# A change to a kernel

A Trainium2 kernel in raw Bass. Each change is traced through the code before it is run; then its result is given, and at the end why.

## The inputs

From the reference program:

~~~python
kernel_name = 'mk_vit_tower_postln_d2_tok_img1024_r4_d6d796'
~~~

The reference program's inputs, by name, type and shape:

~~~text
x: float32 [16, 96, 96, 3]
L0_tok_W_proj: float32 [256, 768]
L0_tok_b_proj: float32 [256]
L0_tok_pos_emb: float32 [36, 256]
L0_attn_Wq: float32 [256, 256]
L0_attn_Wk: float32 [64, 256]
L0_attn_Wv: float32 [64, 256]
L0_attn_W1: float32 [1024, 256]
L0_attn_W2: float32 [256, 1024]
L0_ffn_fast_b: float32 [16, 16]
L0_ffn_w_fc: float32 [1024, 256]
L0_ffn_w_proj: float32 [256, 1024]
L0_ffn_u: float32 [1024, 16]
L0_ffn_v: float32 [16, 256]
L0_ffn_gate: float32 []
L1_attn_Wqkv: float32 [256, 768]
L1_attn_Wout: float32 [256, 256]
L1_ffn_ln_w: float32 [256]
L1_ffn_ln_b: float32 [256]
L1_ffn_router_w: float32 [256, 8]
L1_ffn_gate_w: float32 [8, 256, 512]
L1_ffn_up_w: float32 [8, 256, 512]
L1_ffn_down_w: float32 [8, 512, 256]
L1_ffn_sh_gate: float32 [256, 512]
L1_ffn_sh_up: float32 [256, 512]
L1_ffn_sh_down: float32 [512, 256]
~~~

## The kernel

This version passes the check below. Parts that the changes do not touch are left out, as marked.

~~~python
from contextlib import ExitStack
import numpy as np
import concourse.bass as bass
from concourse import mybir
ALU = mybir.AluOpType
ACT = mybir.ActivationFunctionType
F32 = mybir.dt.float32
F32R = mybir.dt.float32r
BF16 = mybir.dt.bfloat16
I32 = mybir.dt.int32
AX = mybir.AxisListType
P = 128
IMAGES = 16
SEQ = 36
TOK = IMAGES * SEQ
HALF = TOK // 2
PAD = 608
D = 256
DC = D // P
PATCH = 768
PC = PATCH // P
HID = 1024
HC = HID // P
HD = 16
KVW = 4 * HD
RANK = 16
TILE = 96
NT = TOK // TILE
# ... lines 29 to 32 left out
EW = 2 * DC * INNER + IC * D
# ... lines 34 to 38 left out
SETS = 4
# ... lines 40 to 42 left out
ROW = D + 1
# ... lines 44 to 51 left out
def program(nc, patches, w_patch, patch_bias, pos, qkv0, w1, w2, w_fc, w_proj, u, v, fast_b, gate, qkv1, w_out,
            ln_w, ln_b, ln_w_row, ln_b_row, router, experts, shared, consts, out):
    ctx = ExitStack()
    with ctx:
        def sb(name, shape, dt=F32):
            return ctx.enter_context(nc.sbuf_tensor(name, shape, dt))
        def sem(name):
            return ctx.enter_context(nc.semaphore(name))
# ... lines 60 to 81 left out
        fcT = sb("fcT", [P, DC, HID], F32R)
        w2_sb = nc.alloc_sbuf_tensor_at("w2_sb", [P, HC, D], F32, offset=next_place())
        projT = sb("projT", [P, HC, D], F32R)
        x_hi = rounded_at("x_hi", ex_base, 3 * EW, [DC, TOK])
        x_lo = rounded_at("x_lo", ex_base, 3 * EW + DC * TOK, [DC, TOK])
        t4 = rounded_at("t4", ex_base, 3 * EW + 2 * DC * TOK, [TOK])
        r_lo = rounded_at("r_lo", ex_base, 6 * EW, [HC, TOK])
        uT = rounded_at("uT", ex_base, 2 * EW + DC * HID, [HID])
        qkv1_sb = sb("qkv1_sb", [P, DC, 3 * D])
        wo_sb = sb("wo_sb", [P, DC, D])
        hT = sb("hT", [P, DC, PAD])
        BIG = HC * TOK
        r_hi = rounded_at("r_hi", next_place(), 0, [HC, TOK])
# ... lines 95 to 98 left out
        late = sb("late", [P, 4096])
        osb = late[:, 1536:2560].rearrange("p (n r d) -> p n r d", n=2, r=2)
        pflat = late[:, 2560:2560 + 32 * SEQ + 32]
        pT = pflat[:, 0:32 * SEQ].rearrange("p (t q i) -> p t q i", t=16, q=2)
        soft = sb("soft", [P, 2, 32, 64])
        oT = sb("oT", [P, DC, TOK])
        xT = sb("xT", [P, DC, TOK])
        tm = sb("tm", [P, NT, D])
        cst = sb("cst", [P, CONSTS])
        small = sb("small", [P, 512])
        _s = [0]
        def sm(n):
            a = _s[0]
            _s[0] += n
            return small[:, a:a + n]
        pbias = sb("pbias", [P, DC])
        pos_sb = sb("pos_sb", [P, DC, SEQ])
        u_sb = sb("u_sb", [P, HC, RANK])
        v_sb = sb("v_sb", [P, DC, RANK])
# ... lines 118 to 124 stand in the diff
        lnw = sb("lnw", [P, DC])
        lnb = sb("lnb", [P, DC])
        router_sb = sb("router_sb", [P, DC, EXPERTS])
        def const(name):
            a, n = CONST[name]
            return cst[:, a:a + n]
        ident, ones = const("ident"), const("ones")
        fc_scale, proj_scale = sm(HC), sm(DC)
        fc_half, fc_nhalf, proj_half, proj_nhalf = sm(HC), sm(HC), sm(DC), sm(DC)
        fc_rs = sm(HC)
        smax, srec = sm(32), sm(32)
        stats_all, mv_all, veps_all, rstd_all = sm(6 * NT), sm(2 * NT), sm(NT), sm(NT)
        stats, mv, veps, rstd = stats_all[:, 0:6 * TH], mv_all[:, 0:2 * TH], veps_all[:, 0:TH], rstd_all[:, 0:TH]
        veps2 = sm(TH)
        mhalf, rstd2 = sm(NT), sm(TH)
        raws = [xT[:, :, :].rearrange("p a b -> p (a b)"), late[:, 0:4 * HALF]]
        swp = tm[:, :, :].rearrange("p a b -> p (a b)")[:, 0:4 * HALF]
        below = late[:, 0:HID]
        xn = late[:, 0:NT * D].rearrange("p (a b) -> p a b", a=NT)
        xe = late[:, NT * D:NT * D + NT * ROW].rearrange("p (a b) -> p a b", a=NT)
        yt = late[:, NT * D:2 * NT * D].rearrange("p (a b) -> p a b", a=NT)
        empty = late[:, NT * D + NT * ROW:NT * D + NT * ROW + ROW]
# ... lines 147 to 165 left out
        ps = ctx.enter_context(nc.psum_tensor("ps", [P, 8, 512], F32))
        def bank(i):
            return ps[:, i, :]
# ... lines 169 to 175 left out
        h_ready = sem("h_ready")
# ... lines 177 to 194 left out
        up_done = sem("up_done")
        up_act = sem("up_act")
        relu_ready = sem("relu_ready")
        hi_ready = sem("hi_ready")
        sq_ready = sem("sq_ready")
        x_hi_ready = sem("x_hi_ready")
        x_lo_ready = sem("x_lo_ready")
        t_hi_ready = sem("t_hi_ready")
        t_lo_ready = sem("t_lo_ready")
        u_zero = sem("u_zero")
        fb_ready = sem("fb_ready")
        fb_zero = sem("fb_zero")
        mid_ready = sem("mid_ready")
        down_done = sem("down_done")
        x_ready = sem("x_ready")
        tm_done = sem("tm_done")
        rstd2_ready = sem("rstd2_ready")
        xn_ready = sem("xn_ready")
        var_ready = sem("var_ready")
        rstd_ready = sem("rstd_ready")
        tm_ready = sem("tm_ready")
        fm_done = sem("fm_done")
        tern_ready = sem("tern_ready")
        consts_set = sem("consts_set")
# ... lines 219 to 226 stand in the diff
        mask_ready = sem("mask_ready")
        sh_act = sem("sh_act")
        route_done = sem("route_done")
        score_t = sem("score_t")
        pos_ready = sem("pos_ready")
        xe_ready = sem("xe_ready")
        zero_ready = sem("zero_ready")
        slots_zero = sem("slots_zero")
        scattered = sem("scattered")
        slot_ld = [sem(f"slot_ld{s}") for s in range(SLOTS)]
        xs_done, xs_out = sem("xs_done"), sem("xs_out")
        gu_done, th_done, mids_ready = sem("gu_done"), sem("th_done"), sem("mids_ready")
        gated = sem("gated")
        hmT_done, hmT_out = sem("hmT_done"), sem("hmT_out")
        y_done, y_out = sem("y_done"), sem("y_out")
        y_st = [sem(f"y_st{i}") for i in range(2)]
        y_back = [sem(f"y_back{h}") for h in range(2)]
        half_set = sem("half_set")
# ... lines 245 to 269 left out
        def cols(H):
            return slice(H * HALF, (H + 1) * HALF)
        block = ctx.enter_context(nc.Block())
        def keys(H):
            return raws[H][:, 2 * HALF:4 * HALF].rearrange("p (c t) -> p c t", c=DC)
# ... lines 275 to 287 left out
        def h_at(stage, H):
            return 4 * stage + 2 * H + 2
        @block.sync
        def _(sp):
            def half_images(H):
                for j in range(3):
                    sp.dma_start(pat_sb[:, 2 * j:2 * j + 2, cols(H)],
                                 patches[2 * j:2 * j + 2, :, cols(H)].rearrange("k p t -> p k t")
# ... lines 296 to 301 left out
            for dst, src in ((u_sb[:], u), (v_sb[:], v), (fb_sb[:], fast_b),
# ... lines 303 to 326 left out
            for H in range(2):
                sp.dma_start(yt[0:TILE, TH * H:TH * H + TH, :],
                             routed[H * HALF:(H + 1) * HALF, :].rearrange("(t p) d -> p t d", p=TILE)
                             ).then_inc(y_back[H], 16)
            for H in range(2):
                sp.wait_ge(fin_ready, H + 1)
                sp.dma_start(out[H * HALF:(H + 1) * HALF, :].rearrange("(t p) d -> p t d", p=TILE),
# ... lines 334 to 336 left out
        def _(pool):
            nc.gpsimd.memset(hT[:, :, TOK:PAD], 0.0).then_inc(pads_zero, 1)
# ... lines 339 to 353 left out
            def rsqrt(n):
                pool.wait_ge(var_ready, n + 1)
                if n:
                    pool.wait_ge(tm_ready, n)
# ... lines 358 to 360 left out
            nc.gpsimd.memset(fb4[:, :, :], 0.0).then_inc(fb_zero, 1)
            pool.wait_ge(fb_zero, 1)
            pool.wait_ge(L["small"], 16 * 7)
            nc.gpsimd.tensor_copy(fb4[:, :, 0:RANK],
                                  fb_sb[:, :].unsqueeze(1).to_broadcast([RANK, 4, RANK])).then_inc(fb_ready, 1)
# ... lines 366 to 368 left out
            for i in range(2 * HC):
                pool.wait_ge(relu_ready, i + 1)
                if i >= 4:
                    pool.wait_ge(mid_ready, 2 * HC + i - 3)
                nc.gpsimd.tensor_tensor(squares[:, i % 4, :], relus[:, i % 4, :], relus[:, i % 4, :],
                                        ALU.mult).then_inc(sq_ready, 1)
            pool.wait_ge(up_done, 4 * HC)
# ... lines 376 to 425 left out
        def _(act):
            def rope_in(layer, H):
                n = 2 * layer + H
                for i in range(4):
                    act.wait_ge(qk_done, 4 * n + i + 1)
                    nc.scalar.activation(raws[H][:, i * HALF:(i + 1) * HALF], ps[:, i, 0:HALF], ACT.Copy,
                                         scale=0.25 if i < 2 else 1.0).then_inc(raw_out, 1)
            def v_in_grouped():
                act.wait_ge(v_ones, 2)
                act.wait_ge(ring_full, ring[("v", 0, 0)] + 1)
                for q in range(2):
                    for hh in range(2):
# ... lines 438 to 440 left out
                        last = nc.scalar.activation(dst[:, :, :, hh, :],
                                                    src.unsqueeze(2).to_broadcast([SEQ, 32, 2, HD]), ACT.Copy)
                last.then_inc(ring_free, 1)
            def v_in(s):
# ... lines 445 to 447 left out
                for q in range(2):
                    for hh in range(2):
# ... lines 450 to 452 left out
                        last = nc.scalar.activation(dst, src[:, :, :, HD * hh:HD * hh + HD], ACT.Copy)
# ... lines 454 to 459 left out
            def weights_in(n):
                for r in range(4):
# ... lines 462 to 464 left out
                    src = bank(ring_bank("p", n, r)).rearrange("p (t q i) -> p t q i", t=4, q=2)[:, :, :, 0:SEQ]
                    nc.scalar.activation(pT[:, 4 * r:4 * r + 4, :, :], src, ACT.Copy).then_inc(ring_free, 1)
            def heads_out(n):
                s = n % SETS
                act.wait_ge(ring_full, ring[("o", n)] + 1)
                nc.scalar.activation(oT[:, :, s * 4 * SEQ:(s + 1) * 4 * SEQ].rearrange("p c (b i) -> p c b i", i=SEQ),
                                     bank(ring_bank("o", n)).rearrange("p (c b i) -> p c b i", c=DC, b=4)[:, :, :, 0:SEQ],
                                     ACT.Copy).then_inc(ring_free, 1)
            def keys_in(layer, H):
                act.wait_ge(k_roped, 2 * layer + H + 1)
                nc.scalar.activation(k2[:, :, 1, cols(H)], keys(H), ACT.Copy,
                                     scale=const("odd")[:, 1:2]).then_inc(k_ready2, 1)
            def first_tanh(i):
                act.wait_ge(up_done, i + 1)
                nc.scalar.activation(mid[:, i % HC, cols(i // HC)], ps[:, i % 4, 0:HALF], ACT.Tanh,
                                     scale=0.5).then_inc(up_act, 1)
            def attention(layer):
                n0 = SETS * layer
                rope_in(layer, 0)
                if layer == 0:
                    keys_in(0, 0)
                    rope_in(0, 1)
                    softmax_exp(n0)
                    v_in_grouped()
                else:
# ... lines 490 to 494 left out
                    softmax_exp(n0)
                    v_in(3)
                weights_in(n0)
                softmax_exp(n0 + 1)
                weights_in(n0 + 1)
                keys_in(layer, 1)
                heads_out(n0)
                softmax_exp(n0 + 2)
                weights_in(n0 + 2)
                heads_out(n0 + 1)
                softmax_exp(n0 + 3)
# ... lines 506 to 508 left out
                weights_in(n0 + 3)
                heads_out(n0 + 2)
# ... lines 511 to 514 left out
            for i in range(4, HC):
                first_tanh(i)
            heads_out(SETS - 1)
            for i in range(HC, 2 * HC):
                first_tanh(i)
            def ternary_out(r):
                act.wait_ge(tern_done, r + 1)
                if r < 4:
                    dst = fcT[:, r // 2, (r % 2) * 512:(r % 2) * 512 + 512]
                else:
                    dst = projT[:, 2 * (r - 4):2 * (r - 4) + 2, :].rearrange("p a b -> p (a b)")
                nc.scalar.activation(dst, bank(r % 4), ACT.Copy).then_inc(tern_out, 1)
            def x_high(H):
                for m in range(2):
                    act.wait_ge(fm_done, 2 * H + m + 1)
                    nc.scalar.activation(x_hi[:, m, cols(H)], ps[:, 4 + 2 * H + m, 0:HALF],
                                         ACT.Copy).then_inc(x_hi_ready, 1)
            for r in range(4):
                ternary_out(r)
# ... lines 534 to 558 stand in the diff
                act.wait_ge(up_done, 4 * HC + 2 * i + 1)
                nc.scalar.activation(shmid[:, i % IC, cols(i // IC)], ps[:, up_bank(i, 0), 0:HALF], ACT.Tanh,
                                     scale=0.5).then_inc(sh_act, 1)
            def experts_rows(pair):
                act.wait_ge(xe_done, pair + 1)
                for t in (2 * pair, 2 * pair + 1):
                    nc.scalar.activation(xe[0:TILE, t, 0:D], ps[0:TILE, xe_bank(t), (t % 2) * D:(t % 2) * D + D],
                                         ACT.Copy, scale=score[0:TILE, t:t + 1]).then_inc(xe_ready, 1)
            shared_tanh(0)
            shared_tanh(1)
            act.wait_ge(max_ready, 1)
            nc.scalar.activation(score[0:TILE, :], lmax[0:TILE, :], ACT.Tanh, scale=0.5).then_inc(score_t, 1)
            act.wait_ge(score_ready, 1)
            for pair in range(3):
                experts_rows(pair)
            for i in range(2, 2 * IC):
                shared_tanh(i)
            def tokens_out(s):
                act.wait_ge(xs_done, s + 1)
                if s >= 2:
                    act.wait_ge(gu_done, s - 1)
                nc.scalar.activation(xsT[:, s % 2, :, :], bank(0)[:, 0:2 * SLOT].rearrange("p (c t) -> p c t", c=DC),
                                     ACT.Copy).then_inc(xs_out, 1)
            def gate_tanh(s):
# ... lines 583 to 585 left out
                nc.scalar.activation(mids[:, s % 2, :], bank(1 + 2 * (s % 2)), ACT.Tanh, scale=0.5).then_inc(th_done, 1)
# ... lines 587 to 589 left out
            for s in range(SLOTS):
# ... lines 591 to 593 left out
                nc.scalar.activation(hmT[:, s % 2, :, :], bank(5).rearrange("p (c t) -> p c t", c=IC),
                                     ACT.Copy).then_inc(hmT_out, 1)
# ... lines 596 to 602 left out
                nc.scalar.activation(yout[:, s % 2, :], bank(6)[:, 0:D], ACT.Copy).then_inc(y_out, 1)
        @block.vector
        def _(dve):
# ... lines 606 to 611 left out
            def embedding(H, m):
                dve.wait_ge(embedded, 2 * H + m + 1)
                V.scalar_tensor_tensor(
                    hT[:, m, cols(H)].rearrange("p (b t) -> p b t", t=SEQ),
                    ps[:, 4 + 2 * H + m, 0:HALF].rearrange("p (b t) -> p b t", t=SEQ), pbias[:, m:m + 1],
                    pos_sb[:, m, :].unsqueeze(1).to_broadcast([P, 8, SEQ]), ALU.add, ALU.add).then_inc(h_ready, 1)
# ... lines 618 to 620 left out
            def ternary_scale(nat, half, nhalf, scale, name):
                dve.wait_ge(L[name], 16)
                link(V.tensor_reduce(scale, nat, AX.X, ALU.add, apply_absolute_value=True))
                link(V.tensor_scalar(scale, scale, 1.0 / nat.shape[2], 1e-5, ALU.mult, ALU.max))
                V.tensor_scalar(half, scale, 0.5, None, ALU.mult)
                link(V.tensor_scalar(nhalf, scale, -0.5, None, ALU.mult))
# ... lines 627 to 653 left out
            def rope_add(n):
# ... lines 655 to 657 left out
                k = raw[:, 2 * HALF:4 * HALF]
                V.tensor_tensor(k, k, swp[:, 2 * HALF:4 * HALF], ALU.add).then_inc(k_roped, 1)
                if n == 2:
                    dve.wait_ge(down_done, 8)
                V.tensor_tensor(qT[:, :, cols(n % 2)], raw[:, 0:2 * HALF].rearrange("p (a t) -> p a t", a=2),
                                swp[:, 0:2 * HALF].rearrange("p (a t) -> p a t", a=2), ALU.add).then_inc(roped, 1)
                dve.wait_ge(k_roped, n + 1)
            def rope_k(layer, H):
                V.tensor_scalar(k2[:, :, 0, cols(H)], keys(H), const("odd")[:, 0:1], None,
# ... lines 667 to 690 left out
            def attention(layer):
                n, n0 = 2 * layer, SETS * layer
# ... lines 693 to 702 left out
                scores_max(n0)
                rope_sin(n + 1)
                scores_max(n0 + 1)
                rope_cos(n + 1)
                scores_norm(n0)
                rope_add(n + 1)
                rope_k(layer, 1)
                scores_max(n0 + 2)
                scores_norm(n0 + 1)
                if layer == 0:
                    ternary_scale(fc_nat, fc_half, fc_nhalf, fc_scale, "fc")
                scores_max(n0 + 3)
                scores_norm(n0 + 2)
                if layer == 0:
                    for b in range(3):
                        fc_block(b)
                    first_gate(0)
                    first_gate(1)
                    fc_block(3)
                    first_gate(2)
                    first_gate(3)
# ... lines 724 to 729 stand in the diff
            def first_gate(i):
                dve.wait_ge(up_act, i + 1)
                m = mid[:, i % HC, cols(i // HC)]
                V.scalar_tensor_tensor(m, m, 1.0, ps[:, i % 4, 0:HALF], ALU.add, ALU.mult).then_inc(mid_ready, 1)
            def residual(n, H, scale=None):
                for m in range(2):
                    dve.wait_ge(down_done, 4 * n + 2 * H + m + 1)
                    s = 1.0 if scale is None else scale(m)
                    V.scalar_tensor_tensor(xT[:, m, cols(H)], ps[:, model(n, H) + m, 0:HALF], s, hT[:, m, cols(H)],
                                           ALU.mult, ALU.add).then_inc(x_ready, 1)
            def moments(src, n, twice=False):
                for t in range(TH):
                    last = V.bn_stats(stats[0:TILE, 6 * t:6 * t + 6], src(t))
                link(last)
                for t in range(TH):
                    last = V.bn_aggr(mv[0:TILE, 2 * t:2 * t + 2], stats[0:TILE, 6 * t:6 * t + 6])
                link(last)
                if twice:
# ... lines 748 to 755 left out
            def norm(n, H):
# ... lines 757 to 761 left out
                for t in range(TH):
                    last = normalize(tm[0:TILE, TH * H + t, :], rows_of(n, H, t), t)
                last.then_inc(tm_ready, 1)
            def moments_twice(H):
                dve.wait_ge(tm_done, 5 + H)
                if H:
                    dve.wait_ge(rstd2_ready, H)
                moments(lambda t: rows_of(2, H, t), 4 + H, True)
                dve.wait_ge(var_ready, 5 + H)
                if H:
                    dve.wait_ge(ratio_ready, H)
                link(V.reciprocal(veps[0:TILE, :], veps[0:TILE, :]))
                V.scalar_tensor_tensor(q4[0:TILE, :], veps2[0:TILE, :], 4.0, veps[0:TILE, :], ALU.mult,
                                       ALU.mult).then_inc(q4_ready, 1)
            def norm_twice(H):
                dve.wait_ge(o_done, 2 * SETS)
                dve.wait_ge(rstd2_ready, H + 1)
                for t in range(TH):
                    last = V.tensor_scalar(xn[0:TILE, TH * H + t, :], rows_of(2, H, t), mv[0:TILE, 2 * t:2 * t + 1],
                                           rstd2[0:TILE, t:t + 1], ALU.subtract, ALU.mult)
                last.then_inc(xn_ready, 1)
            def feature_major(n, H):
                for m in range(2):
                    dve.wait_ge(fm_done, 4 * n + 2 * H + m + 1)
                    V.tensor_copy(hT[:, m, cols(H)], ps[:, 4 + 2 * H + m, 0:HALF]).then_inc(h_ready, 1)
            def x_low(H):
                for m in range(2):
                    dve.wait_ge(x_hi_ready, 2 * H + m + 1)
                    V.tensor_tensor(x_lo[:, m, cols(H)], ps[:, 4 + 2 * H + m, 0:HALF],
                                    x_hi[:, m, cols(H)].bitcast(F32), ALU.subtract).then_inc(x_lo_ready, 1)
            def t_low(H):
# ... lines 793 to 799 stand in the diff
                dve.wait_ge(sq_ready, i + 1)
                r = (slice(None), i % HC, cols(i // HC))
                V.tensor_tensor(r_lo[r], squares[:, i % 4, :], r_hi[r].bitcast(F32),
                                ALU.subtract).then_inc(mid_ready, 1)
            attention(0)
            dve.wait_ge(L["small"], 16 * 7)
            for i in range(4, 2 * HC):
                first_gate(i)
                if i in (4, 6, 8):
                    fc_block(3 + i // 2)
            ternary_scale(proj_nat, proj_half, proj_nhalf, proj_scale, "proj")
            for b in range(DC):
                ternary(proj_nat, proj_half, proj_nhalf, b, HC + b)
            link(V.reciprocal(fc_rs, fc_scale))
            link(V.tensor_scalar(fc_rs, fc_rs, gate_sb[:, 0:1], None, ALU.mult))
            link(V.tensor_tensor(u_sb[:], u_sb[:], fc_rs.unsqueeze(2).to_broadcast([P, HC, RANK]), ALU.mult))
            dve.wait_ge(u_zero, 1)
            B4 = [P, HC, 2, RANK]
            whole = u_sb[:, :, :].unsqueeze(2).to_broadcast(B4)
            u_hi, u_lo = u4[:, :, 0:2, 0:RANK].bitcast(F32R), u4[:, :, 2:4, 0:RANK].bitcast(F32R)
            link(V.tensor_copy(u_hi, whole))
            V.tensor_tensor(u_lo, whole, u4[:, :, 0:2, 0:RANK], ALU.subtract).then_inc(u_ready, 1)
            residual(0, 0, lambda m: 0.5)
            norm(0, 0)
            residual(0, 1, lambda m: 0.5)
            x_low(0)
            feature_major(0, 0)
            norm(0, 1)
            for H in range(2):
                t_low(H)
                for i in range(HC * H, HC * H + HC):
                    square_low(i)
# ... lines 832 to 838 stand in the diff
            norm(1, 1)
            feature_major(1, 1)
            attention(1)
            def shared_gate(i):
                dve.wait_ge(sh_act, i + 1)
                m = shmid[:, i % IC, cols(i // IC)]
                link(V.scalar_tensor_tensor(m, m, 1.0, ps[:, up_bank(i, 0), 0:HALF], ALU.add, ALU.mult))
                dve.wait_ge(up_done, 4 * HC + 2 * i + 2)
                V.scalar_tensor_tensor(m, m, 0.5, ps[:, up_bank(i, 1), 0:HALF], ALU.mult,
                                       ALU.mult).then_inc(mid_ready, 1)
            def experts_input(H):
                for m in range(2):
# ... lines 851 to 857 stand in the diff
            moments_twice(1)
            norm_twice(1)
            shared_gate(0)
            experts_input(1)
            T8 = [TILE, NT, EXPERTS]
            def t8(a):
                return a[0:TILE, :].rearrange("p (t e) -> p t e", e=EXPERTS)
            iota = const("iota")[0:TILE, :].unsqueeze(1).to_broadcast(T8)
            logits = ps[0:TILE, 3, 0:NT * EXPERTS].rearrange("p (t e) -> p t e", e=EXPERTS)
            dve.wait_ge(route_done, 2)
            V.tensor_reduce(lmax[0:TILE, :], logits, AX.X, ALU.max).then_inc(max_ready, 1)
            dve.wait_ge(max_ready, 1)
            link(V.tensor_tensor(t8(gt8), logits, lmax[0:TILE, :].unsqueeze(2).to_broadcast(T8), ALU.is_lt))
            link(V.scalar_tensor_tensor(t8(gt8), t8(gt8), float(EXPERTS), iota, ALU.mult, ALU.add))
            link(V.tensor_reduce(eidx[0:TILE, :], t8(gt8), AX.X, ALU.min))
            V.tensor_tensor(t8(ohot), iota, eidx[0:TILE, :].unsqueeze(2).to_broadcast(T8),
                            ALU.is_equal).then_inc(ohot_ready, 1)
            V.tensor_scalar(here1[0:TILE, :], eidx[0:TILE, :], float(SLOT), float(PART), ALU.mult, ALU.add)
# ... lines 876 to 914 left out
            def base(t):
                dve.wait_ge(shdown_done, t + 1)
                V.scalar_tensor_tensor(tm[0:TILE, t, :], xn[0:TILE, t, :], ratio[0:TILE, t:t + 1],
# ... lines 918 to 921 left out
            def slot_rows():
                for s in range(SLOTS):
                    dve.wait_ge(slot_ld[s], 16)
                back = slot_x[:, :, D:ROW].rearrange("p s o -> p (s o)")
                link(V.scalar_tensor_tensor(ids8, back, float(TOK), const("slot"), ALU.is_ge, ALU.mult))
                V.scalar_tensor_tensor(yidx[:, :], ids8, float(SLOT), back, ALU.mult,
                                       ALU.add).then_inc(yidx_ready, 1)
            slot_rows()
            for s in range(SLOTS):
                dve.wait_ge(th_done, s + 1)
                h = mids[:, s % 2, :]
                V.scalar_tensor_tensor(h, h, 1.0, bank(1 + 2 * (s % 2)), ALU.add, ALU.mult).then_inc(gated, 1)
                dve.wait_ge(gated, s + 1)
                V.scalar_tensor_tensor(h, h, 0.5, bank(2 + 2 * (s % 2)), ALU.mult, ALU.mult).then_inc(mids_ready, 1)
            for t in range(EARLY, NT):
                base(t)
            def sums(H):
                dve.wait_ge(y_back[H], 16)
                for t in range(TH * H, TH * H + TH):
                    dve.wait_ge(base_ready, t + 1)
                    V.tensor_tensor(yt[0:TILE, t, :], yt[0:TILE, t, :], tm[0:TILE, t, :],
# ... lines 943 to 964 left out
        def _(pe):
            mm, tr = nc.tensor.matmul, nc.tensor.transpose
            def embed(H, m, k):
                pe.wait_ge(L[f"wp{k}"], 16)
                pe.wait_ge(L[f"patches{3 * H + k // 2}"], 16)
                last = mm(ps[:, 4 + 2 * H + m, 0:HALF], wp_sb[:, k, m * P:(m + 1) * P], pat_sb[:, k, cols(H)],
# ... lines 971 to 983 left out
            def projections(layer, H, w, stage):
                pe.wait_ge(h_ready, h_at(stage, H))
                if H:
                    pe.wait_ge(raw_out, 4 * (2 * layer + 1))
                for i in range(4):
                    for k in range(DC):
                        last = mm(ps[:, i, 0:HALF], w[:, k, i * P:(i + 1) * P], hT[:, k, cols(H)],
                                  start=(k == 0), stop=(k == DC - 1))
                    last.then_inc(qk_done, 1)
            def grouped_values(w):
                into = ring_place("v", 0, 0)
                for b in range(IMAGES):
                    for k in range(DC):
                        last = mm(ps[64 * (b % 2):64 * (b % 2) + SEQ, into, (b // 2) * KVW:(b // 2 + 1) * KVW],
                                  hT[:, k, SEQ * b:SEQ * b + SEQ], w[:, k, 2 * D:2 * D + KVW],
# ... lines 999 to 1004 left out
            def set_values(s):
                into = ring_place("v", 1, s)
                for r in range(2):
                    for q in range(2):
                        b = 4 * s + 2 * r + q
                        for k in range(DC):
                            last = mm(ps[64 * q:64 * q + SEQ, into, r * D:(r + 1) * D],
                                      hT[:, k, SEQ * b:SEQ * b + SEQ], qkv1_sb[:, k, 2 * D:3 * D],
                                      start=(k == 0), stop=(k == DC - 1))
                last.then_inc(ring_full, 1)
            def scores(n):
# ... lines 1016 to 1018 left out
                for g in range(4):
                    mm(ps[:, g, 0:8 * SEQ], mask_bf[:, 0:P],
                       mask_bf[:, P:P + SEQ].unsqueeze(1).to_broadcast([P, 8, SEQ]), start=True, stop=False)
                for r in range(2):
                    for c in range(DC):
                        for q in range(2):
                            b = 4 * s + 2 * r + q
                            at = (2 * r + c) * 2 * SEQ
                            for g in range(4):
                                rows = slice(32 * g, 32 * g + 32)
                                last = mm(ps[64 * q:64 * q + SEQ, g, at:at + 2 * SEQ],
                                          qT[rows, c, SEQ * b:SEQ * b + SEQ], k2[rows, c, :, SEQ * b:SEQ * b + SEQ],
                                          start=False, stop=(r == 1 and c == 1))
                last.then_inc(s_done, 1)
            def weights(n):
                for r in range(4):
                    into = bank(ring_place("p", n, r))
# ... lines 1036 to 1041 left out
            def values(n):
# ... lines 1043 to 1047 left out
                for r in range(2):
                    for c in range(DC):
                        for g in range(4):
                            t = 4 * g + 2 * r + c
                            h = 8 * c + 2 * g
                            for q in range(2):
                                at = (2 * t + q) * SEQ
                                last = mm(ps[64 * q:64 * q + 64, 6 + r, h * (HD + 1):(h + 2) * (HD + 1)],
# ... lines 1056 to 1058 left out
            def heads(n):
                pe.wait_ge(o_norm, n + 1)
                into = bank(ring_place("o", n))
                for r in range(2):
                    for c in range(DC):
                        at = c * 2 * P + r * P
                        last = tr(into[:, at:at + P], osb[:, n % 2, r, c * P:(c + 1) * P], ident)
                last.then_inc(ring_full, 1)
            def attention(layer, w, stage, between, before_last, in_last=None):
                n0 = SETS * layer
# ... lines 1069 to 1081 left out
                pe.wait_ge(pads_zero, 2 + layer)
                scores(n0)
                if layer:
                    set_values(3)
                else:
                    grouped_values(w)
                scores(n0 + 1)
                weights(n0)
                values(n0)
                weights(n0 + 1)
                pe.wait_ge(roped, 2 * layer + 2)
                pe.wait_ge(k_ready, 2 * layer + 2)
                pe.wait_ge(k_ready2, 2 * layer + 2)
                scores(n0 + 2)
                heads(n0)
                values(n0 + 1)
                scores(n0 + 3)
                weights(n0 + 2)
                heads(n0 + 1)
# ... lines 1101 to 1110 stand in the diff
                        if m == 0:
                            wait(k)
                        last = mm(ps[:, model(n, H) + m, 0:HALF], w[:, k, m * P:(m + 1) * P], src[:, k, cols(H)],
                                  start=(k == 0), stop=(k == depth - 1))
                    last.then_inc(down_done, 1)
            def token_major(n, H):
                pe.wait_ge(x_ready, 4 * n + 2 * H + 2)
                for t in range(TH):
                    for m in range(2):
                        at = (t % 2) * D + m * P
                        last = tr(ps[0:TILE, model(n, H) + t // 2, at:at + P],
                                  xT[:, m, H * HALF + t * TILE:H * HALF + (t + 1) * TILE], ident)
                last.then_inc(tm_done, 1)
            def back(n, H, src):
                for m in range(2):
                    for t in range(TH):
                        last = tr(ps[:, third(H, m) if n == 2 else normed(n, H) + m, t * TILE:(t + 1) * TILE],
                                  src[0:TILE, TH * H + t, m * P:(m + 1) * P], ident[0:TILE, 0:TILE])
                    last.then_inc(fm_done, 1)
            pe.wait_ge(L["qkv0"], 16)
            def first_up(i):
# ... lines 1132 to 1134 left out
                for k in range(DC):
                    last = mm(ps[:, i % 4, 0:HALF], w1_sb[:, k, m * P:(m + 1) * P], oT[:, k, cols(H)],
                              start=(k == 0), stop=(k == DC - 1))
                last.then_inc(up_done, 1)
# ... lines 1139 to 1147 left out
            heads(SETS - 1)
# ... lines 1149 to 1153 left out
            down(0, 1, w2_sb, mid, HC, lambda k: pe.wait_ge(mid_ready, HC + k + 1), chunks=(0,))
            token_major(0, 0)
            down(0, 1, w2_sb, mid, HC, lambda k: None, chunks=(1,))
            def transpose_ternary(r):
                pe.wait_ge(tern_ready, 4 * (r % 2) + 4 if r < 4 else HC + DC)
                if r >= 4:
                    pe.wait_ge(tern_out, r - 3)
                for j in range(4):
                    if r < 4:
                        k, m = r // 2, 4 * (r % 2) + j
                        src = fc_nat[:, m, k * P:(k + 1) * P]
                    else:
                        k, m = 2 * (r - 4) + j // 2, j % 2
                        src = proj_nat[:, m, k * P:(k + 1) * P]
                    last = tr(ps[:, r % 4, j * P:(j + 1) * P], src, ident)
                last.then_inc(tern_done, 1)
            for r in range(4):
                transpose_ternary(r)
            pe.wait_ge(tm_ready, 1)
            back(0, 0, tm)
# ... lines 1174 to 1216 stand in the diff
                        if m == 0:
                            pe.wait_ge(mid_ready, (2 + H) * HC + k + 1)
                        for x in (r_hi, r_lo):
                            last = mm(ps[:, 4 + 2 * H + m, 0:HALF], projT[:, k, m * P:(m + 1) * P],
# ... lines 1221 to 1229 stand in the diff
            def second_half_back():
                pe.wait_ge(tm_ready, 4)
                back(1, 1, tm)
            pe.wait_ge(L["qkv1"], 16)
            def first_half_out():
                pe.wait_ge(L["wo"], 16)
                pe.wait_ge(ring_free, ring[("o", SETS + 1)] + 1)
                pe.wait_ge(s_sub, 4 * SETS)
                down(2, 0, wo_sb, oT, DC, lambda k: None)
            attention(1, qkv1_sb, 2, second_half_back, first_half_out, lambda: token_major(2, 0))
            heads(2 * SETS - 1)
            pe.wait_ge(ring_free, ring[("o", 2 * SETS - 1)] + 1)
            down(2, 1, wo_sb, oT, DC, lambda k: None)
            pe.wait_ge(xn_ready, 1)
            back(2, 0, xn)
            token_major(2, 1)
            def shared_up(i):
                H, m = i // IC, i % IC
                pe.wait_ge(h_ready, h_at(3, H))
                if i >= 2:
                    pe.wait_ge(mid_ready, 4 * HC + i - 1)
                for g, at in ((0, GATE0), (1, UP0)):
                    for k in range(DC):
                        last = mm(ps[:, up_bank(i, g), 0:HALF],
                                  sh[:, at + k * INNER + m * P:at + k * INNER + (m + 1) * P], hT[:, k, cols(H)],
                                  start=(k == 0), stop=(k == DC - 1))
                    last.then_inc(up_done, 1)
            def shared_down(t):
                for k in range(IC):
                    last = mm(ps[0:TILE, shared_bank(t), 0:D], shmid[:, k, t * TILE:(t + 1) * TILE],
                              sh[:, DOWN0 + k * D:DOWN0 + (k + 1) * D], start=(k == 0), stop=(k == IC - 1))
                last.then_inc(shdown_done, 1)
            def route(H):
                pe.wait_ge(h_ready, h_at(3, H))
                for t in range(TH * H, TH * H + TH):
                    for k in range(DC):
                        last = mm(ps[0:TILE, 3, t * EXPERTS:(t + 1) * EXPERTS], hT[:, k, t * TILE:(t + 1) * TILE],
                                  router_sb[:, k, :], start=(k == 0), stop=(k == DC - 1))
                last.then_inc(route_done, 1)
            def rows_back(pair):
                for t in (2 * pair, 2 * pair + 1):
                    for m in range(DC):
                        at = (t % 2) * D + m * P
                        last = tr(ps[0:TILE, xe_bank(t), at:at + P], hT[:, m, t * TILE:(t + 1) * TILE], ident)
# ... lines 1274 to 1278 left out
            back(2, 1, xn)
# ... lines 1280 to 1284 left out
            for e in range(NT):
                mm(ps[:, 5, NT * EXPERTS:(NT + 1) * EXPERTS], ones[0:TILE, :], ohot[0:TILE, e * EXPERTS:(e + 1) * EXPERTS],
                   start=(e == 0), stop=(e == NT - 1))
            mm(ps[0:TILE, 5, 0:NT * EXPERTS], const("tri")[0:TILE, :], ohot[0:TILE, :], start=True, stop=False)
            for d in range(1, NT):
                last = mm(ps[0:TILE, 5, d * EXPERTS:NT * EXPERTS], ones[0:TILE, 0:TILE],
# ... lines 1291 to 1299 left out
            def slot_tokens(s):
# ... lines 1301 to 1303 left out
                for c in range(DC):
                    last = tr(bank(0)[:, c * P:(c + 1) * P], slot_x[:, s, c * P:(c + 1) * P], ident)
                last.then_inc(xs_done, 1)
            def slot_up(s, part):
# ... lines 1308 to 1316 left out
                for g, at, k in steps:
                    into, begin = bank(1 + 2 * (s % 2) + g), at + k * INNER
                    mm(into[0:PART, :], xsT[:, s % 2, k, 0:PART], ex[:, bass.ds(expert[s] * EW + begin, INNER)],
                       start=(k == 0), stop=(k == DC - 1))
                    last = mm(into[PART:SLOT, :], xsT[:, s % 2, k, PART:SLOT],
# ... lines 1322 to 1324 left out
            def slot_middle(s):
# ... lines 1326 to 1328 left out
                for c in range(IC):
                    last = tr(bank(5)[:, c * P:(c + 1) * P], mids[:, s % 2, c * P:(c + 1) * P], ident)
                last.then_inc(hmT_done, 1)
            def slot_down(s):
# ... lines 1333 to 1335 left out
                for k in range(IC):
                    begin = DOWN0 + k * D
                    mm(bank(6)[0:PART, 0:D], hmT[:, s % 2, k, 0:PART], ex[:, bass.ds(expert[s] * EW + begin, D)],
                       start=(k == 0), stop=(k == IC - 1))
                    last = mm(bank(6)[PART:SLOT, 0:D], hmT[:, s % 2, k, PART:SLOT],
# ... lines 1341 to 1386 left out
def kernel(x, L0_tok_W_proj, L0_tok_b_proj, L0_tok_pos_emb, L0_attn_Wq, L0_attn_Wk, L0_attn_Wv, L0_attn_W1,
# ... lines 1388 to 1394 left out
    def heads(w):
        return np.repeat(a(w).reshape(4, HD, D), 4, axis=0).reshape(D, D).T
# ... lines 1397 to 1399 left out
    rows = {
# ... lines 1401 to 1404 left out
        "qkv0": chunked(np.concatenate([a(L0_attn_Wq).T, heads(L0_attn_Wk), a(L0_attn_Wv).T], axis=1)),
# ... lines 1406 to 1427 left out
    for name, v in rows.items():
# ... lines 1429 to 1435 left out
~~~

## The check

Each version is built for the chip and then run in the instruction-level simulator with its race detector on. The run must end, and the outputs must be finite and agree with the reference within bounds. A version can fail by a data race, a semaphore race, a deadlock, NaN or inf, wrong values, a read of memory that it has not written, or a refusal by the build. The simulator fills memory that was never written with NaN and refuses most reads of bytes that still belong to an earlier tile.

## Change 1, to the kernel above

~~~diff
--- before.py
+++ after.py
@@ -118,7 +118,7 @@
         fb_sb = sb("fb_sb", [RANK, RANK])
         gate_sb = sb("gate_sb", [P, 1])
         fb4 = under(4, HC * 4 * 32, 4, 32)[0:RANK]
-        relus = xT[:, :, :].rearrange("p a b -> p (a b)").rearrange("p (n t) -> p n t", n=4)
+        relus = late[:, 0:4 * HALF].rearrange("p (n t) -> p n t", n=4)
         squares = under(4, (HC + 1) * 4 * 32, 4, HALF)
         u4 = under(4, 0, HC, 4 * 32).rearrange("p m (g r) -> p m g r", g=4)
         t1 = oT[0:RANK, 0, :]
@@ -219,8 +219,10 @@
         tern_done = sem("tern_done")
         tern_out = sem("tern_out")
         u_ready = sem("u_ready")
-        r_done = sem("r_done")
-        r_out = sem("r_out")
+        u_done = sem("u_done")
+        u_out = sem("u_out")
+        t_done = sem("t_done")
+        t1_ready = sem("t1_ready")
         vb_zero = sem("vb_zero")
         v_ones = sem("v_ones")
         p_pad = sem("p_pad")
@@ -534,25 +536,34 @@
             x_high(0)
             for r in range(4, 8):
                 ternary_out(r)
-            for r in range(2):
-                act.wait_ge(r_done, r + 1)
-                nc.scalar.activation(uT[:, r * 512:(r + 1) * 512], bank(r), ACT.Copy).then_inc(r_out, 1)
-            for H in range(2):
-                act.wait_ge(r_done, 3 + 2 * H)
-                nc.scalar.activation(t1[:, cols(H)], ps[0:RANK, 2, 0:HALF], ACT.Copy).then_inc(r_out, 1)
-                act.wait_ge(r_done, 4 + 2 * H)
-                nc.scalar.activation(t4[:, cols(H)], ps[:, 3, 0:HALF], ACT.Copy).then_inc(t_hi_ready, 1)
-                for i in range(HC * H, HC * H + HC):
-                    act.wait_ge(up_done, 2 * HC + i + 1)
-                    if i >= 4:
-                        act.wait_ge(sq_ready, i - 3)
-                    nc.scalar.activation(relus[:, i % 4, :], ps[:, i % 4, 0:HALF], ACT.Relu,
-                                         scale=fc_scale[:, i % HC:i % HC + 1]).then_inc(relu_ready, 1)
-                    act.wait_ge(relu_ready, i + 1)
-                    nc.scalar.activation(r_hi[:, i % HC, cols(H)], relus[:, i % 4, :],
-                                         ACT.Square).then_inc(hi_ready, 1)
-                    if i == 2:
-                        x_high(1)
+            def u_rows(r):
+                act.wait_ge(u_done, r + 1)
+                nc.scalar.activation(uT[:, r * 512:(r + 1) * 512], bank(r), ACT.Copy).then_inc(u_out, 1)
+            def low_rank(H):
+                act.wait_ge(t_done, 2 * H + 1)
+                nc.scalar.activation(t1[:, cols(H)], ps[0:RANK, 4 + 2 * H, 0:HALF], ACT.Copy).then_inc(t1_ready, 1)
+            def high_part(H):
+                act.wait_ge(t_done, 2 * H + 2)
+                nc.scalar.activation(t4[:, cols(H)], ps[:, 5 + 2 * H, 0:HALF], ACT.Copy).then_inc(t_hi_ready, 1)
+            low_rank(0)
+            u_rows(0)
+            high_part(0)
+            u_rows(1)
+            for i in range(2 * HC):
+                act.wait_ge(up_done, 2 * HC + i + 1)
+                if i >= 4:
+                    act.wait_ge(sq_ready, i - 3)
+                nc.scalar.activation(relus[:, i % 4, :], ps[:, i % 4, 0:HALF], ACT.Relu,
+                                     scale=fc_scale[:, i % HC:i % HC + 1]).then_inc(relu_ready, 1)
+                act.wait_ge(relu_ready, i + 1)
+                nc.scalar.activation(r_hi[:, i % HC, cols(i // HC)], relus[:, i % 4, :],
+                                     ACT.Square).then_inc(hi_ready, 1)
+                if i == 2:
+                    x_high(1)
+                if i == 5:
+                    low_rank(1)
+                if i == 7:
+                    high_part(1)
             attention(1)
             heads_out(2 * SETS - 1)
             def shared_tanh(i):
@@ -724,6 +735,7 @@
                     fc_block(4)
                 else:
                     residual(2, 0)
+                    moments_twice(0)
                 scores_norm(n0 + 3)
             def fc_block(b):
                 ternary(fc_nat, fc_half, fc_nhalf, b, b - 1)
@@ -793,7 +805,7 @@
                 dve.wait_ge(t_hi_ready, H + 1)
                 for g in (1, 3):
                     rows = slice(32 * g, 32 * g + 32)
-                    V.tensor_tensor(t4[rows, cols(H)], ps[rows, 3, 0:HALF], t4[rows, cols(H)].bitcast(F32),
+                    V.tensor_tensor(t4[rows, cols(H)], ps[rows, 5 + 2 * H, 0:HALF], t4[rows, cols(H)].bitcast(F32),
                                     ALU.subtract).then_inc(t_lo_ready, 1)
             def square_low(i):
                 dve.wait_ge(hi_ready, i + 1)
@@ -832,7 +844,8 @@
                     if i == 1:
                         x_low(1)
                         feature_major(0, 1)
-            residual(1, 0, lambda m: proj_scale[:, m:m + 1])
+                    if i == HC + 3:
+                        residual(1, 0, lambda m: proj_scale[:, m:m + 1])
             norm(1, 0)
             residual(1, 1, lambda m: proj_scale[:, m:m + 1])
             feature_major(1, 0)
@@ -851,7 +864,6 @@
                     dve.wait_ge(fm_done, 8 + 2 * H + m + 1)
                     V.tensor_scalar(hT[:, m, cols(H)], ps[:, third(H, m), 0:HALF], lnw[:, m:m + 1],
                                     lnb[:, m:m + 1], ALU.mult, ALU.add).then_inc(h_ready, 1)
-            moments_twice(0)
             norm_twice(0)
             residual(2, 1)
             experts_input(0)
@@ -1101,10 +1113,10 @@
                 values(n0 + 2)
                 before_last()
                 weights(n0 + 3)
-                heads(n0 + 2)
                 if in_last:
                     in_last()
                 values(n0 + 3)
+                heads(n0 + 2)
             def down(n, H, w, src, depth, wait, chunks=(0, 1)):
                 for m in chunks:
                     for k in range(depth):
@@ -1174,43 +1186,60 @@
             token_major(0, 1)
             for r in range(4, 8):
                 transpose_ternary(r)
-            pe.wait_ge(tern_out, 6)
-            pe.wait_ge(u_ready, 1)
-            for r in range(2):
+            def low_rank(H):
+                pe.wait_ge(h_ready, h_at(1, H))
+                pe.wait_ge(x_lo_ready, 2 * H + 2)
+                for k in range(DC):
+                    last = mm(ps[0:RANK, 4 + 2 * H, 0:HALF], v_sb[:, k, :], hT[:, k, cols(H)], start=(k == 0),
+                              stop=(k == 1))
+                last.then_inc(t_done, 1)
+            def mixed(H):
+                pe.wait_ge(fb_ready, 1)
+                pe.wait_ge(t1_ready, H + 1)
+                mm(ps[:, 5 + 2 * H, 0:HALF], fb4[:, :, :].rearrange("p g r -> p (g r)"), t1[:, cols(H)], start=True,
+                   stop=True).then_inc(t_done, 1)
+            def u_rows(r):
+                pe.wait_ge(tern_out, 5 + r)
+                pe.wait_ge(u_ready, 1)
                 for j in range(4):
                     last = tr(bank(r)[:, j * P:(j + 1) * P], u4[:, 4 * r + j, :, :].rearrange("p g r -> p (g r)"),
                               ident)
-                last.then_inc(r_done, 1)
+                last.then_inc(u_done, 1)
+            def fc_part(i):
+                m = i % HC
+                if i >= 4:
+                    pe.wait_ge(relu_ready, i - 3)
+                for k in range(DC):
+                    for x in (x_hi, x_lo):
+                        mm(ps[:, i % 4, 0:HALF], fcT[:, k, m * P:(m + 1) * P], x[:, k, cols(i // HC)],
+                           start=(k == 0 and x is x_hi), stop=False)
+            def u_part(i):
+                m, H = i % HC, i // HC
+                pe.wait_ge(t_lo_ready, 2 * H + 2)
+                mm(ps[:, i % 4, 0:HALF], uT[:, m * P:(m + 1) * P], t4[:, cols(H)], start=False,
+                   stop=True).then_inc(up_done, 1)
+            low_rank(0)
+            u_rows(0)
+            u_rows(1)
+            mixed(0)
             pe.wait_ge(tern_out, 8)
-            pe.wait_ge(r_out, 2)
-            pe.wait_ge(fb_ready, 1)
-            for H in range(2):
-                if H:
-                    pe.wait_ge(relu_ready, HC)
-                pe.wait_ge(h_ready, h_at(1, H))
-                for k in range(DC):
-                    last = mm(ps[0:RANK, 2, 0:HALF], v_sb[:, k, :], hT[:, k, cols(H)], start=(k == 0), stop=(k == 1))
-                last.then_inc(r_done, 1)
-                pe.wait_ge(r_out, 3 + H)
-                mm(ps[:, 3, 0:HALF], fb4[:, :, :].rearrange("p g r -> p (g r)"), t1[:, cols(H)], start=True,
-                   stop=True).then_inc(r_done, 1)
-                pe.wait_ge(x_lo_ready, 2 * H + 2)
-                for m in range(HC):
-                    i = HC * H + m
-                    if m == 3:
-                        pe.wait_ge(t_lo_ready, 2 * H + 2)
-                    if m >= 4:
-                        pe.wait_ge(relu_ready, i - 3)
-                    for k in range(DC):
-                        for x in (x_hi, x_lo):
-                            mm(ps[:, i % 4, 0:HALF], fcT[:, k, m * P:(m + 1) * P], x[:, k, cols(H)],
-                               start=(k == 0 and x is x_hi), stop=False)
-                    pe.wait_ge(t_lo_ready, 2 * H + 2)
-                    mm(ps[:, i % 4, 0:HALF], uT[:, m * P:(m + 1) * P], t4[:, cols(H)], start=False,
-                       stop=True).then_inc(up_done, 1)
-                    if i == 2:
-                        pe.wait_ge(tm_ready, 2)
-                        back(0, 1, tm)
+            pe.wait_ge(u_out, 2)
+            for i in range(4):
+                fc_part(i)
+            pe.wait_ge(tm_ready, 2)
+            back(0, 1, tm)
+            for i in range(4):
+                u_part(i)
+            for i in range(4, HC):
+                fc_part(i)
+                u_part(i)
+                if i == 5:
+                    low_rank(1)
+            mixed(1)
+            for i in range(HC, HC + 4):
+                fc_part(i)
+            for i in range(HC, HC + 4):
+                u_part(i)
             def down_parts(H, chunks=(0, 1)):
                 for m in chunks:
                     for k in range(HC):
@@ -1221,9 +1250,11 @@
                                       x[:, k, cols(H)], start=(k == 0 and x is r_hi), stop=(k == HC - 1 and x is r_lo))
                     last.then_inc(down_done, 1)
             down_parts(0)
-            down_parts(1, chunks=(0,))
+            for i in range(HC + 4, 2 * HC):
+                fc_part(i)
+                u_part(i)
             token_major(1, 0)
-            down_parts(1, chunks=(1,))
+            down_parts(1)
             pe.wait_ge(tm_ready, 3)
             back(1, 0, tm)
             token_major(1, 1)
~~~

### Trace

1. The diff, hunk by hunk.
 - `relus` moves from `xT` to `late[:, 0:1152]` (HALF = 288).
 - `r_done`/`r_out` become `u_done`, `u_out`, `t_done`, `t1_ready`.
 - ACT: u rows, low rank and t4 are reordered, reading banks 0/1, 4+2H and 5+2H. `low_rank(1)` and `high_part(1)` run after i = 5 and 7.
 - DVE: `moments_twice(0)` moves into `attention(1)` before `scores_norm(n0 + 3)`. `t_low` reads bank 5+2H. `residual(1, 0)` moves after `square_low(11)`.
 - PE: `heads(n0 + 2)` goes behind `values(n0 + 3)` in both layers. The fc loop is split into `fc_part`/`u_part`, and `down_parts(0)` comes before tiles 12 to 15.

2. Who else uses `late[:, 0:1152]`? `raws[1]` is the same range, `below` is 0:1024, and `xn` starts at 0; `osb` starts at 1536. The first relu write waits `up_done` 17, whose increment follows `pe.wait_ge(t_lo_ready, 2)`. DVE reaches `t_low(0)` only after the ternary work, and PE has waited `tern_ready` 10 and `tern_out` 8. Layer 0's `raws[1]` is older still. The printed users are closed; lines 147 to 165 are left out and could hold other views.

3. The next writer of that range is `rope_in(1, 1)` on ACT. It needs `qk_done`, behind `h_ready` at h_at(2, 1) = 12. That is `feature_major(1, 1)`, after `square_low(15)` waited `sq_ready` 16, which is Pool's last read of `relus`. ACT's own Square is covered by `hi_ready` 16 on the same path.

4. Banks 4 and 5, H = 0. `low_rank(0)` writes bank 4 after `h_ready` h_at(1, 0) = 6 and `x_lo_ready` 2. Four embeddings plus two copies make 6. `x_low(0)` itself waited `x_hi_ready` 1 and 2, so all three readers of banks 4 and 5 are done. `mixed(0)` writes bank 5 later on PE, under the same waits. ACT's copy to `t4` precedes `t_low`'s read of bank 5 through `t_hi_ready` 1, so ACT and DVE do not meet there. `down_parts(0)` rewrites 4 and 5 after PE waited `t1_ready` 1 and `t_lo_ready` 2.

5. Banks 6 and 7, H = 1. `low_rank(1)` waits `h_ready` 8 and `x_lo_ready` 4, which close `x_high(1)`, `x_low(1)` and `feature_major(0, 1)`. `mixed(1)` waits `t1_ready` 2. `down_parts(1)` follows `u_part(8)`, which waited `t_lo_ready` 4, so ACT's and DVE's reads are over.

6. The old code waited `fb_ready` before multiplying by `v_sb`; Pool had waited `L["small"]` 112 before that. The new `low_rank(0)` lacks it. Can it read `v_sb` before its DMA lands? It waits `h_ready` 6, incremented by DVE after `dve.wait_ge(L["small"], 16 * 7)` that follows `attention(0)`. The order survives by that other path. `mixed` still waits `fb_ready` for `fb4`.

7. Banks 0 to 3. `u_rows(0)` waits `tern_out` 5 (round 4, bank 0) and `u_rows(1)` waits 6 (round 5, bank 1). `fc_part(0..3)` follows `tern_out` 8 and `u_out` 2. Each open group has its own bank, one `start` in it, and `back(0, 1, tm)` between them writes banks that `x_high(1)` reads as 6 and 7. The Trainium skill's page on PSUM says a first_mm clears bits of its own bank only, so the four partial sums survive. Tiles 4 and up wait `relu_ready` i−3, after the read of the bank's former tile.

8. Does the start lock up? ACT: `low_rank(0)` needs `t_done` 1; `u_rows(0)` needs `u_done` 1; `high_part(0)` needs `t_done` 2; `u_rows(1)` needs `u_done` 2. PE gives t 1, u 1, u 2, then after `t1_ready` 1 gives t 2. PE then needs `u_out` 2 and `tm_ready` 2; DVE's `norm(0, 1)` stands before `t_low(0)`. No cycle.

9. Middle trips. PE after `u_part(5)` needs `x_lo_ready` 4: DVE does `x_low(1)` after `square_low(1)`, and ACT does `x_high(1)` after i = 2, all fed by `u_part(0..3)`. ACT after i = 5 needs `t_done` 3, which PE gives after `u_part(5)`. ACT after i = 7 needs `t_done` 4, from `mixed(1)` after `u_part(7)`. `fc_part(8..11)` needs `relu_ready` 5 to 8, given before ACT enters `high_part(1)`. `u_part(8)` needs `t_lo_ready` 4, after `square_low(7)`. Pool's square 7 needs `mid_ready` 20, that is `square_low(3)`. All advance.

10. Last trips. `down_parts(0)` waits `mid_ready` 17 to 24, met by `square_low(0..7)`. DVE, after `square_low(11)`, waits `down_done` 5 and 6, which need nothing of squares 12 to 15. Tiles 12 to 15 wait `relu_ready` 9 to 12. `token_major(1, 0)` waits `x_ready` 6 and then overwrites the banks the residual read. `down_parts(1)` gives 7 and 8, the values `residual(1, 1)` asks for. Pool's last square waits `mid_ready` 28 = 16 + 12, `square_low(11)`, before the residual.

11. `residual(1, 0)` writes `xT` while tiles 12 to 15 still run. With `relus` in `late` nothing else there uses `xT`; `token_major(0, 1)` preceded the PE work that gives `down_done` 6. `fc_part` reads `x_hi`/`x_lo`, not `xT`.

12. `moments_twice(0)` waits `tm_done` 5, from `token_major(2, 0)`, which waits `x_ready` 10 from the residual just before it. On PE that `in_last()` stands after `weights(n0 + 3)` and before `values(n0 + 3)`. Could `weights` need DVE's later `scores_norm(n0 + 3)`? Its waits are left out. The value product carries a ones column in a block of width HD + 1 a head and `heads` waits `o_norm`, so the norm follows values. The ACT queue also puts exp directly before `weights_in`. `mv` and `veps` are not touched by the printed code until `norm_twice(0)`; Pool's `rsqrt` still waits `var_ready`.

13. `heads(n0 + 2)` behind `values(n0 + 3)`: relative order of ring writes stays p then o, since `values` writes banks 6 and 7. `scores_norm(n0 + 2)` precedes all later DVE work, so `o_norm` comes. ACT waits for the heads longer, but `weights_in(n0 + 3)` is before `heads_out(n0 + 2)`, so `values` is fed first. `osb` is split by n % 2, so the norm of n0 + 3 does not touch the set still to be read.

14. Semaphore count grows by two; the total is not printed. The expert loads' waits are left out; a load keyed on `down_done` 6 over x_hi would now be early, but Pool's printed wait is `up_done` 4*HC.

15. Weighed: no fault on the printed lines. The riskiest new access is the early `residual(1, 0)` write to `xT`, closed by moving `relus` to `late` and by `down_done` 6. Next is the `v_sb` read without `fb_ready`, closed by DVE's `L["small"]` wait. The remaining doubt is in unprinted lines. A pass is forecast.

Verdict before the run: it passes the check (chance of passing: 83 in 100).

### Result

The version passed the check. It also gave the right result on a Trainium2 chip.

## Why change 1 passed

A near version failed with a data race:

~~~text
RaceCondition: Single-core race (core 0)
WRITE(xT) without proper synchronization with prior op WRITE(xT) which is DVE instruction #134, but this WRITE is only synchronized with DVE instructions through #129.
Prior Instruction I-1030 : DVE TensorScalarPtr wait:S[down_done]>=5 out=[dt.float32@xT_set:[[1152, 128], [1, 288]]] in=[dt.float32@ps_set+2048:[[4096, 128], [1, 288]], dt.float32@small_set+8:[[512, 128], [1, 1]], dt.float32@hT_set:[[1216, 128], [1, 288]]] op0=AluOpType.mult reverse0=False op1=AluOpType.add reverse1=False apply_transpose=False is_tensor_scalar_addr=False is_scalar_tensor_tensor=True is_tensor_tensor_scan=False negate_second_output=False  update:S[x_ready]++1
[cut]
~~~

From that version to this one:

~~~diff
--- before.py
+++ after.py
@@ -119,5 +119,5 @@
         gate_sb = sb("gate_sb", [P, 1])
         fb4 = under(4, HC * 4 * 32, 4, 32)[0:RANK]
-        relus = xT[:, :, :].rearrange("p a b -> p (a b)").rearrange("p (n t) -> p n t", n=4)
+        relus = late[:, 0:4 * HALF].rearrange("p (n t) -> p n t", n=4)
         squares = under(4, (HC + 1) * 4 * 32, 4, HALF)
         u4 = under(4, 0, HC, 4 * 32).rearrange("p m (g r) -> p m g r", g=4)
~~~

The riskiest place is the early `residual(1, 0, lambda m: proj_scale[:, m:m + 1])`, now run after `square_low(11)` while tiles 12 to 15 are still to come. It writes `xT[:, m, cols(H)]`. The kernel before the change kept `relus` in `xT`, viewed as four slots of 288, so slot 0 and the residual's m = 0 output were the same bytes; that was safe because the residual followed the whole loop, `square_low(15)` included.

The near version kept the old view with the early residual. Its message names that residual (`S[down_done]>=5`) as DVE #134. The later write is cut off; it is likely ACT's Relu of tile 12 into slot 0. That Relu waits `up_done` 29 and `sq_ready` 9. The strongest path back to DVE runs through `u_part` and `t_lo_ready` 4, the end of `t_low(1)`. Four squares, 8 to 11, then the residual give 129 + 5 = 134, which fits the message.

`relus = late[:, 0:4 * HALF].rearrange("p (n t) -> p n t", n=4)` removes the overlap. The deciding rule, that a later write to bytes that a DVE instruction wrote needs proper synchronization with it, comes from the message. The columns `late[:, 0:4 * HALF]` are free then as far as the printed lines show: their next known writer, `rope_in(1, 1)`, stands behind `h_ready` 12, after `square_low(15)`.

The trace in hindsight. Step 11 decided it, with steps 2 and 3 for the new home in `late`: it named the early `xT` write and the `relus` move that makes it safe.



Several steps rested on left-out lines: step 2 on the views in lines 147 to 165, step 12 on the waits of `weights` and on the lines between `softmax_exp(n0 + 3)` and `weights_in(n0 + 3)`, step 13 on the waits of `values`, step 14 on the semaphore total and expert loads. The pass settles these for this build in the simulator, and the chip's right result was seen separately. Which of those unseen lines give the order stays unknown.

To carry over. When a write is moved earlier into a loop that still has trips to run, check whether any scratch view used by the remaining trips aliases its destination, and follow the waits of the next write to that slot back to the moved one.
